# A change to a kernel

A Trainium2 kernel in Tile. Each change is traced through the code before it is run; then its result is given, and at the end why.

## The inputs

The reference program's inputs, by name, type and shape:

~~~text
L0_attn_a_x: float32 [8, 512, 256]
L0_attn_a_W_q: float32 [256, 256]
L0_attn_a_W_k: float32 [256, 256]
L0_attn_a_W_v: float32 [256, 256]
L0_attn_b_q_w: float32 [16, 64, 256]
L0_attn_b_q_b: float32 [16, 1, 64]
L0_attn_b_k_w: float32 [16, 64, 256]
L0_attn_b_k_b: float32 [16, 1, 64]
L0_attn_b_v_w: float32 [16, 64, 256]
L0_attn_b_v_b: float32 [16, 1, 64]
L0_attn_b_l_w: float32 [256, 1024]
L0_attn_b_l_b: float32 [1, 256]
L0_ffn_W_r: float32 [256, 256]
L0_ffn_W_k: float32 [256, 256]
L0_ffn_W_v: float32 [256, 256]
L0_ffn_mu_r: float32 [256]
L0_ffn_mu_k: float32 [256]
~~~

## The kernel

This version passes the check below.

~~~python
from contextlib import ExitStack
import concourse.bass as bass
import concourse.tile as tile
from concourse import mybir
from concourse._compat import with_exitstack
from concourse.masks import make_identity
F32 = mybir.dt.float32
AF = mybir.ActivationFunctionType
ALU = mybir.AluOpType
AX = mybir.AxisListType
P = 128
B, S, D = 8, 512, 256
H, HD = 16, 64
NT = S // P
KC = D // P
NP = H // 2
LN_EPS = 1e-5
NORM_EPS = 1e-12
@with_exitstack
def kernel_body(ctx: ExitStack, tc: tile.TileContext, a: dict, out: bass.AP):
    nc = tc.nc
    const = ctx.enter_context(tc.tile_pool(name="const", bufs=1))
    res = ctx.enter_context(tc.tile_pool(name="res", bufs=4))
    one = ctx.enter_context(tc.tile_pool(name="one", bufs=1))
    two = ctx.enter_context(tc.tile_pool(name="two", bufs=2))
    small = ctx.enter_context(tc.tile_pool(name="small", bufs=4))
    vpool = ctx.enter_context(tc.tile_pool(name="vpool", bufs=3))
    epool = ctx.enter_context(tc.tile_pool(name="epool", bufs=6))
    cpool = ctx.enter_context(tc.tile_pool(name="cpool", bufs=9))
    ps_sc = ctx.enter_context(tc.tile_pool(name="ps_sc", bufs=2, space=bass.MemoryType.PSUM))
    ps_cx = ctx.enter_context(tc.tile_pool(name="ps_cx", bufs=1, space=bass.MemoryType.PSUM))
    ps_mm = ctx.enter_context(tc.tile_pool(name="ps_mm", bufs=3, space=bass.MemoryType.PSUM))
    x = {}
    def load_x(b):
        x[b] = res.tile([P, NT, D], F32, tag="x", name=f"x_{b}")
        nc.sync.dma_start(out=x[b], in_=a["x"][b].rearrange("(t p) d -> p t d", p=P))
    def weight(name, shape, queue):
        t = const.tile(shape, F32, tag=name, name=name)
        queue.dma_start(out=t, in_=a[name])
        return t
    load_x(0)
    wkv = weight("wkv", [P, KC, 2 * D], nc.scalar)
    wq = weight("wq", [P, KC, D], nc.sync)
    mu = weight("mu", [P, 2, KC], nc.gpsimd)
    fr = weight("fr", [P, KC, D], nc.scalar)
    fk = weight("fk", [P, KC, D], nc.sync)
    fv = weight("fv", [P, KC, D], nc.scalar)
    qb = weight("qb", [P, NP], nc.gpsimd)
    kb = weight("kb", [P, NP], nc.gpsimd)
    vb = const.tile([P, H * HD], F32, tag="vb", name="vb")
    nc.gpsimd.dma_start(out=vb, in_=a["vb"].partition_broadcast(P))
    lb = const.tile([P, 1, D], F32, tag="lb", name="lb")
    nc.gpsimd.dma_start(out=lb[:, 0, :], in_=a["lb"].partition_broadcast(P))
    av = weight("av", [P, KC, H * HD], nc.sync)
    ak = weight("ak", [P, KC, H * HD], nc.scalar)
    aq = weight("aq", [P, KC, H * HD], nc.sync)
    load_x(1)
    al = weight("al", [P, NP, D], nc.scalar)
    ident = const.tile([P, P], F32, tag="ident", name="ident")
    make_identity(nc, ident)
    mean_s = const.tile([P, P], F32, tag="mean_s", name="mean_s")
    nc.gpsimd.memset(mean_s, 1.0 / S)
    neg_half = const.tile([P, 2 * NT], F32, tag="neg_half", name="neg_half")
    nc.gpsimd.memset(neg_half, -0.5)
    qb8 = const.tile([P, NP], F32, tag="qb8", name="qb8")
    nc.vector.tensor_scalar(qb8, qb, HD**-0.5, None, ALU.mult)
    def bank(name):
        return ps_mm.tile([P, 512], F32, tag="mm", name=name)
    def normed_t(src, name, dst, at):
        mv = small.tile([P, NT, 2], F32, tag="mv", name=f"mv_{name}")
        for t in range(NT):
            st = small.tile([P, 6], F32, tag="st", name=f"st_{name}_{t}")
            nc.vector.bn_stats(st, src[:, t, :])
            nc.vector.bn_aggr(mv[:, t, :], st)
        rstd = small.tile([P, NT], F32, tag="rstd", name=f"rstd_{name}")
        nc.gpsimd.tensor_scalar(rstd, mv[:, :, 1], LN_EPS, 1.0, ALU.add, ALU.mult)
        nc.gpsimd.tensor_tensor(rstd, rstd, neg_half[:, :NT], ALU.pow)
        yield
        xn = one.tile([P, NT, D], F32, tag="xn", name=f"xn_{name}")
        for t in range(NT):
            nc.vector.tensor_scalar(
                xn[:, t, :], src[:, t, :], mv[:, t, 0:1], rstd[:, t : t + 1],
                ALU.subtract, ALU.mult,
            )
        yield
        for kc in range(KC):
            ps = bank(f"tr_{name}_{kc}")
            for t in range(NT):
                nc.tensor.transpose(
                    ps[:, t * P : (t + 1) * P], xn[:, t, kc * P : (kc + 1) * P], ident
                )
            if kc % 2 == 0:
                nc.scalar.copy(dst[:, kc, at : at + S], ps)
            else:
                nc.vector.tensor_copy(dst[:, kc, at : at + S], ps)
        yield
    def rows(name, lhs, rhs, tp):
        ps = bank(name)
        for u in range(2):
            t = 2 * tp + u
            n = len(lhs)
            for i in range(n):
                nc.tensor.matmul(
                    ps[:, u * D : (u + 1) * D],
                    lhsT=lhs[i][:, t * P : (t + 1) * P],
                    rhs=rhs[:, i, :],
                    start=(i == 0),
                    stop=(i == n - 1),
                )
        return ps
    def ffn(xb, name):
        xp = one.tile([P, KC, S + 1], F32, tag="xp", name=f"xp_{name}")
        nc.gpsimd.memset(xp[:, :, 0:1], 0.0)
        yield from normed_t(xb, name, xp, 1)
        xr = one.tile([P, KC, S], F32, tag="xr", name=f"xr_{name}")
        xk = one.tile([P, KC, S], F32, tag="xk", name=f"xk_{name}")
        nc.gpsimd.tensor_tensor(xr, xp[:, :, 1 : S + 1], xp[:, :, 0:S], ALU.subtract)
        for i, dst in ((1, xk), (0, xr)):
            for kc in range(KC):
                nc.vector.scalar_tensor_tensor(
                    dst[:, kc, :], xr[:, kc, :], mu[:, i, kc : kc + 1], xp[:, kc, 0:S],
                    ALU.mult, ALU.add,
                )
        yield
        r = two.tile([P, NT, D], F32, tag="er", name=f"r_{name}")
        for tp in range(NT // 2):
            ps = rows(f"r_{name}_{tp}", [xr[:, kc, :] for kc in range(KC)], fr, tp)
            rt = r[:, 2 * tp : 2 * tp + 2, :].rearrange("p t d -> p (t d)")
            nc.scalar.activation(rt, ps, AF.Exp, scale=-1.0)
            nc.gpsimd.tensor_scalar(rt, rt, 1.0, 1.0, ALU.add, ALU.mult)
            nc.vector.reciprocal(rt, rt)
            yield
        ka = two.tile([P, KC, S], F32, tag="ka", name=f"ka_{name}")
        for dc in range(KC):
            ps = bank(f"k_{name}_{dc}")
            for kc in range(KC):
                nc.tensor.matmul(
                    ps, lhsT=fk[:, kc, dc * P : (dc + 1) * P], rhs=xk[:, kc, :],
                    start=(kc == 0), stop=(kc == KC - 1),
                )
            rl = two.tile([P, S], F32, tag="rl", name=f"rl_{name}_{dc}")
            nc.scalar.activation(rl, ps, AF.Relu)
            nc.vector.tensor_mul(ka[:, dc, :], ps, rl)
            yield
        for tp in range(NT // 2):
            ps = rows(f"o_{name}_{tp}", [ka[:, kc, :] for kc in range(KC)], fv, tp)
            rt = r[:, 2 * tp : 2 * tp + 2, :].rearrange("p t d -> p (t d)")
            xt = xb[:, 2 * tp : 2 * tp + 2, :].rearrange("p t d -> p (t d)")
            nc.vector.tensor_mul(rt, ps, rt)
            nc.gpsimd.tensor_tensor(xt, xt, rt, ALU.add)
            yield
    xta, vh = {}, {}
    def front(b):
        xb = x[b]
        xt = two.tile([P, KC, S], F32, tag="xt", name=f"xt_{b}")
        yield from normed_t(xb, f"a{b}", xt, 0)
        ss = small.tile([P, 2, NT], F32, tag="ss", name=f"ss_{b}")
        kv = two.tile([P, NT, D], F32, tag="ka", name=f"kv_{b}")
        qs = two.tile([P, NT, D], F32, tag="er", name=f"qs_{b}")
        for t in range(NT):
            ps = bank(f"kv_{b}_{t}")
            for kc in range(KC):
                nc.tensor.matmul(
                    ps, lhsT=xt[:, kc, t * P : (t + 1) * P], rhs=wkv[:, kc, :],
                    start=(kc == 0), stop=(kc == KC - 1),
                )
            vs = two.tile([P, D], F32, tag="av", name=f"av_{b}_{t}")
            nc.scalar.copy(vs, ps[:, D:])
            sq = two.tile([P, D], F32, tag="sq", name=f"sqk_{b}_{t}")
            nc.scalar.activation(sq, ps[:, :D], AF.Square, accum_out=ss[:, 0, t : t + 1])
            nc.vector.tensor_mul(kv[:, t, :], ps[:, :D], vs)
            yield
        for tp in range(NT // 2):
            ps = rows(f"q_{b}_{tp}", [xt[:, kc, :] for kc in range(KC)], wq, tp)
            for u in range(2):
                t = 2 * tp + u
                sq = two.tile([P, D], F32, tag="sq", name=f"sqq_{b}_{t}")
                nc.scalar.activation(
                    sq, ps[:, u * D : (u + 1) * D], AF.Square, accum_out=ss[:, 1, t : t + 1]
                )
            nc.scalar.copy(qs[:, 2 * tp : 2 * tp + 2, :].rearrange("p t d -> p (t d)"), ps)
            yield
        rn = small.tile([P, 2, NT], F32, tag="rn", name=f"rn_{b}")
        nc.gpsimd.tensor_scalar(rn, ss, NORM_EPS**2, 1.0, ALU.max, ALU.mult)
        rnf = rn.rearrange("p a t -> p (a t)")
        nc.gpsimd.tensor_tensor(rnf, rnf, neg_half, ALU.pow)
        yield
        ps = bank(f"gf_{b}")
        for t in range(NT):
            mk = two.tile([P, P], F32, tag="mk", name=f"mk_{b}_{t}")
            nc.vector.tensor_scalar(mk, mean_s, rn[:, 0, t : t + 1], None, ALU.mult)
            nc.tensor.matmul(
                ps[:, :D], lhsT=mk, rhs=kv[:, t, :], start=(t == 0), stop=(t == NT - 1)
            )
        gf = two.tile([P, D], F32, tag="gf", name=f"gf_{b}")
        nc.scalar.copy(gf, ps[:, :D])
        yield
        for t in range(NT):
            nc.vector.scalar_tensor_tensor(
                qs[:, t, :], qs[:, t, :], rn[:, 1, t : t + 1], gf, ALU.mult, ALU.mult
            )
        nc.gpsimd.tensor_tensor(xb, xb, qs, ALU.add)
        yield
        yield from ffn(xb, f"f{b}")
        xta[b] = two.tile([P, KC, S], F32, tag="xt", name=f"xta_{b}")
        yield from normed_t(xb, f"n{b}", xta[b], 0)
        nc.gpsimd.tensor_tensor(xb, xb, lb.to_broadcast([P, NT, D]), ALU.add)
        for half in range(2):
            v = vpool.tile([P, NT, 512], F32, tag="v", name=f"v_{b}_{half}")
            vh[b, half] = v
            cols = slice(half * 512, half * 512 + 512)
            for t in range(NT):
                ps = bank(f"v_{b}_{half}_{t}")
                for kc in range(KC):
                    nc.tensor.matmul(
                        ps, lhsT=xta[b][:, kc, t * P : (t + 1) * P], rhs=av[:, kc, cols],
                        start=(kc == 0), stop=(kc == KC - 1),
                    )
                nc.vector.tensor_tensor(v[:, t, :], ps, vb[:, cols], ALU.add)
                if t % 2:
                    yield
    ctxt = {}
    def tail(b):
        xb = x[b]
        for tp in range(NT // 2):
            ps = rows(f"y_{b}_{tp}", [ctxt[b, p] for p in range(NP)], al, tp)
            xt = xb[:, 2 * tp : 2 * tp + 2, :].rearrange("p t d -> p (t d)")
            nc.vector.tensor_tensor(xt, ps, xt, ALU.add)
            yield
        yield from ffn(xb, f"g{b}")
        nc.sync.dma_start(out=out[b].rearrange("(t p) d -> p t d", p=P), in_=xb)
    qk, es, sums, vsc, cps = {}, {}, {}, {}, {}
    def project(g):
        b, p = divmod(g, NP)
        cols = slice(p * P, (p + 1) * P)
        kt = two.tile([P, S], F32, tag="kt", name=f"kt_{g}")
        qt = two.tile([P, S], F32, tag="qt", name=f"qt_{g}")
        for w, dst in ((ak, kt), (aq, qt)):
            ps = bank(f"qk_{g}")
            for kc in range(KC):
                nc.tensor.matmul(
                    ps, lhsT=w[:, kc, cols], rhs=xta[b][:, kc, :],
                    start=(kc == 0), stop=(kc == KC - 1),
                )
            if dst is kt:
                nc.vector.tensor_scalar(kt, ps, kb[:, p : p + 1], None, ALU.add)
            else:
                nc.scalar.activation(
                    qt, ps, AF.Identity, bias=qb8[:, p : p + 1], scale=HD**-0.5
                )
            yield
        qk[g] = (kt, qt)
    def scores(g, c):
        kt, qt = qk[g]
        if c == 0:
            sums[g] = small.tile([P, NT, 2], F32, tag="sums", name=f"sums_{g}")
        ps = ps_sc.tile([P, 2, S], F32, tag="sc", name=f"sc_{g}_{c}")
        for j in range(2):
            hs = slice(j * HD, (j + 1) * HD)
            nc.tensor.matmul(
                ps[:, j, :], lhsT=kt[hs, c * P : (c + 1) * P], rhs=qt[hs, :],
                start=True, stop=True,
            )
        nm = small.tile([P, 2], F32, tag="nm", name=f"nm_{g}_{c}")
        nc.vector.tensor_reduce(nm, ps, AX.X, ALU.max, negate=True)
        e = epool.tile([P, 2, S], F32, tag="e", name=f"e_{g}_{c}")
        for j in range(2):
            nc.scalar.activation(
                e[:, j, :], ps[:, j, :], AF.Exp, bias=nm[:, j : j + 1],
                accum_out=sums[g][:, c, j : j + 1],
            )
        es[g, c] = e
    def scale_v(g):
        b, p = divmod(g, NP)
        rs = small.tile([P, NT, 2], F32, tag="rs", name=f"rs_{g}")
        nc.vector.reciprocal(rs, sums[g])
        vs = two.tile([P, NT, 2, HD], F32, tag="vs", name=f"vs_{g}")
        cols = slice((p % 4) * P, (p % 4 + 1) * P)
        nc.gpsimd.tensor_tensor(
            vs,
            vh[b, p // 4][:, :, cols].rearrange("p t (j d) -> p t j d", j=2),
            rs.unsqueeze(3).to_broadcast([P, NT, 2, HD]),
            ALU.mult,
        )
        vsc[g] = vs
    def context(g, c):
        if c == 0:
            cps[g] = ps_cx.tile([P, S], F32, tag="cx", name=f"cx_{g}")
        for j in range(2):
            nc.tensor.matmul(
                cps[g][j * HD : (j + 1) * HD, :], lhsT=vsc[g][:, c, j, :],
                rhs=es[g, c][:, j, :], start=(c == 0), stop=(c == NT - 1),
            )
        if c == NT - 1:
            b, p = divmod(g, NP)
            ctxt[b, p] = cpool.tile([P, S], F32, tag="ctx", name=f"ctx_{g}")
            nc.scalar.copy(ctxt[b, p], cps[g])
    def drain(steps):
        for _ in steps:
            pass
    def background(b):
        if b > 0:
            yield from tail(b - 1)
        if b + 1 < B:
            yield from front(b + 1)
    drain(front(0))
    drain(project(0))
    for c in range(NT):
        scores(0, c)
    drain(project(1))
    scale_v(0)
    STEPS = 41
    SLOTS = 6 * NT
    for b in range(B):
        if b + 2 < B:
            load_x(b + 2)
        fill = background(b)
        done = 0
        for p in range(NP):
            g = b * NP + p
            ahead = project(g + 2) if g + 2 < B * NP else iter(())
            if p == 6:
                drain(fill)
            for c in range(NT):
                if g + 1 < B * NP:
                    scores(g + 1, c)
                context(g, c)
                next(ahead, None)
                while done * SLOTS < STEPS * (p * NT + c + 1):
                    next(fill, None)
                    done += 1
            drain(ahead)
            if g + 1 < B * NP:
                scale_v(g + 1)
        drain(fill)
    drain(tail(B - 1))
def kernel(**inputs):
    import numpy as np
    import concourse.bacc as bacc
    from concourse.bass_utils import run_bass_kernel_spmd
    i = {k: np.asarray(v) for k, v in inputs.items()}
    def chunks(w):
        return np.ascontiguousarray(w.reshape(-1, P, w.shape[1]).transpose(1, 0, 2))
    def per_row(v):
        return np.ascontiguousarray(v.reshape(-1, P).T)
    A, F, T = "L0_attn_a_", "L0_ffn_", "L0_attn_b_"
    heads = {k: i[T + k + "_w"].reshape(H * HD, D).T for k in "qkv"}
    arrays = {
        "x": np.ascontiguousarray(i[A + "x"]),
        "wkv": chunks(np.concatenate([i[A + "W_k"].T, i[A + "W_v"].T], axis=1)),
        "wq": chunks(i[A + "W_q"].T),
        "fr": chunks(i[F + "W_r"].T),
        "fk": chunks(i[F + "W_k"].T),
        "fv": chunks(i[F + "W_v"].T),
        "mu": np.ascontiguousarray(
            np.stack([per_row(i[F + "mu_r"]), per_row(i[F + "mu_k"])], axis=1)
        ),
        "aq": chunks(heads["q"]),
        "ak": chunks(heads["k"]),
        "av": chunks(heads["v"]),
        "qb": per_row(i[T + "q_b"]),
        "kb": per_row(i[T + "k_b"]),
        "vb": np.ascontiguousarray(i[T + "v_b"].reshape(-1)),
        "al": chunks(i[T + "l_w"].T),
        "lb": np.ascontiguousarray(i[T + "l_b"].reshape(-1)),
    }
    nc = bacc.Bacc("TRN2", target_bir_lowering=False, num_devices=1)
    args = {
        k: nc.dram_tensor(f"in_{k}", v.shape, mybir.dt.from_np(v.dtype), kind="ExternalInput").ap()
        for k, v in arrays.items()
    }
    out = nc.dram_tensor("out_0", (B, S, D), F32, kind="ExternalOutput").ap()
    with tile.TileContext(nc) as tc:
        kernel_body(tc, args, out)
    r = run_bass_kernel_spmd(nc, [{f"in_{k}": v for k, v in arrays.items()}], core_ids=[0])
    return r.results[0]["out_0"]
~~~

## The check

Each version is built for the chip and then run in the instruction-level simulator with its race detector on. The run must end, and the outputs must be finite and agree with the reference within bounds. A version can fail by a data race, a semaphore race, a deadlock, NaN or inf, wrong values, a read of memory that it has not written, or a refusal by the build. The simulator fills memory that was never written with NaN and refuses most reads of bytes that still belong to an earlier tile. Tile gives a tile its slot at its first write; tiles of one tag take their slots in the order in which the code first writes them, while other ready work may be reordered; a deadlock over slots is found when the kernel is built.

## Change 1, to the kernel above

~~~diff
--- before.py
+++ after.py
@@ -14,8 +14,56 @@
 NT = S // P
 KC = D // P
 NP = H // 2
+PB = 2 * NP
 LN_EPS = 1e-5
 NORM_EPS = 1e-12
+BANK = 1.72
+ATT = 3.8
+class Steps:
+    def __init__(self, gen, due, now):
+        self.gen, self.due = gen, due
+        self.advance(now)
+    def advance(self, now):
+        step = next(self.gen, None)
+        self.live = step is not None
+        if self.live:
+            self.cost, wait, self.gate = step
+            self.ready = now + wait
+class Order:
+    def __init__(self):
+        self.chains, self.now, self.period = [], 0.0, -1
+    def add(self, gen, due):
+        self.chains.append(Steps(gen, due, self.now))
+    def run(self, c):
+        self.now = max(self.now, c.ready) + c.cost
+        c.advance(self.now)
+        if not c.live:
+            self.chains.remove(c)
+    def able(self):
+        a = [c for c in self.chains if c.ready <= self.now and c.gate <= self.period]
+        return min(a, key=lambda c: c.due) if a else None
+    def fill(self, budget, most=99):
+        start = self.now
+        while most:
+            c = self.able()
+            if c is None or (c.cost and self.now - start + c.cost / 2 > budget):
+                break
+            most -= c.cost > 0
+            self.run(c)
+        return self.now - start
+    def until(self, period):
+        while True:
+            late = [c for c in self.chains if c.due < period]
+            if not late:
+                return
+            c = self.able()
+            if c is None or c not in late:
+                c = min(late, key=lambda c: (c.ready, c.due))
+            self.run(c)
+    def finish(self):
+        self.period = 10**6
+        while self.chains:
+            self.run(self.able() or min(self.chains, key=lambda c: c.ready))
 @with_exitstack
 def kernel_body(ctx: ExitStack, tc: tile.TileContext, a: dict, out: bass.AP):
     nc = tc.nc
@@ -24,38 +72,45 @@
     one = ctx.enter_context(tc.tile_pool(name="one", bufs=1))
     two = ctx.enter_context(tc.tile_pool(name="two", bufs=2))
     small = ctx.enter_context(tc.tile_pool(name="small", bufs=4))
-    vpool = ctx.enter_context(tc.tile_pool(name="vpool", bufs=3))
     epool = ctx.enter_context(tc.tile_pool(name="epool", bufs=6))
-    cpool = ctx.enter_context(tc.tile_pool(name="cpool", bufs=9))
+    cpool = ctx.enter_context(tc.tile_pool(name="cpool", bufs=8))
     ps_sc = ctx.enter_context(tc.tile_pool(name="ps_sc", bufs=2, space=bass.MemoryType.PSUM))
     ps_cx = ctx.enter_context(tc.tile_pool(name="ps_cx", bufs=1, space=bass.MemoryType.PSUM))
     ps_mm = ctx.enter_context(tc.tile_pool(name="ps_mm", bufs=3, space=bass.MemoryType.PSUM))
+    ctx.enter_context(tc.manual_schedule())
     x = {}
-    def load_x(b):
+    def load_x(b, split=False):
         x[b] = res.tile([P, NT, D], F32, tag="x", name=f"x_{b}")
-        nc.sync.dma_start(out=x[b], in_=a["x"][b].rearrange("(t p) d -> p t d", p=P))
+        rows = a["x"][b].rearrange("(t p) d -> p t d", p=P)
+        if split:
+            for t in range(NT):
+                nc.sync.dma_start(out=x[b][:, t, :], in_=rows[:, t, :])
+        else:
+            nc.sync.dma_start(out=x[b], in_=rows)
     def weight(name, shape, queue):
         t = const.tile(shape, F32, tag=name, name=name)
         queue.dma_start(out=t, in_=a[name])
         return t
-    load_x(0)
+    load_x(0, split=True)
     wkv = weight("wkv", [P, KC, 2 * D], nc.scalar)
-    wq = weight("wq", [P, KC, D], nc.sync)
+    wq = weight("wq", [P, KC, D], nc.scalar)
     mu = weight("mu", [P, 2, KC], nc.gpsimd)
+    fk = weight("fk", [P, KC, D], nc.sync)
     fr = weight("fr", [P, KC, D], nc.scalar)
-    fk = weight("fk", [P, KC, D], nc.sync)
-    fv = weight("fv", [P, KC, D], nc.scalar)
+    fv = weight("fv", [P, KC, D], nc.sync)
     qb = weight("qb", [P, NP], nc.gpsimd)
     kb = weight("kb", [P, NP], nc.gpsimd)
+    ak = weight("ak", [P, KC, H * HD], nc.scalar)
+    aq = weight("aq", [P, KC, H * HD], nc.sync)
+    load_x(1)
+    av = weight("av", [P, KC, H * HD], nc.scalar)
     vb = const.tile([P, H * HD], F32, tag="vb", name="vb")
     nc.gpsimd.dma_start(out=vb, in_=a["vb"].partition_broadcast(P))
     lb = const.tile([P, 1, D], F32, tag="lb", name="lb")
     nc.gpsimd.dma_start(out=lb[:, 0, :], in_=a["lb"].partition_broadcast(P))
-    av = weight("av", [P, KC, H * HD], nc.sync)
-    ak = weight("ak", [P, KC, H * HD], nc.scalar)
-    aq = weight("aq", [P, KC, H * HD], nc.sync)
-    load_x(1)
-    al = weight("al", [P, NP, D], nc.scalar)
+    al = weight("al", [P, NP, D], nc.sync)
+    load_x(2)
+    load_x(3)
     ident = const.tile([P, P], F32, tag="ident", name="ident")
     make_identity(nc, ident)
     mean_s = const.tile([P, P], F32, tag="mean_s", name="mean_s")
@@ -64,9 +119,11 @@
     nc.gpsimd.memset(neg_half, -0.5)
     qb8 = const.tile([P, NP], F32, tag="qb8", name="qb8")
     nc.vector.tensor_scalar(qb8, qb, HD**-0.5, None, ALU.mult)
+    order = Order()
     def bank(name):
         return ps_mm.tile([P, 512], F32, tag="mm", name=name)
-    def normed_t(src, name, dst, at):
+    def normed_t(src, name, dst, at, wait):
+        yield 0, wait, 0
         mv = small.tile([P, NT, 2], F32, tag="mv", name=f"mv_{name}")
         for t in range(NT):
             st = small.tile([P, 6], F32, tag="st", name=f"st_{name}_{t}")
@@ -75,14 +132,14 @@
         rstd = small.tile([P, NT], F32, tag="rstd", name=f"rstd_{name}")
         nc.gpsimd.tensor_scalar(rstd, mv[:, :, 1], LN_EPS, 1.0, ALU.add, ALU.mult)
         nc.gpsimd.tensor_tensor(rstd, rstd, neg_half[:, :NT], ALU.pow)
-        yield
-        xn = one.tile([P, NT, D], F32, tag="xn", name=f"xn_{name}")
+        yield 0, 4.6, 0
+        xn = one.tile([P, NT, D], F32, tag=f"xn{name[0] == 'g'}", name=f"xn_{name}")
         for t in range(NT):
             nc.vector.tensor_scalar(
                 xn[:, t, :], src[:, t, :], mv[:, t, 0:1], rstd[:, t : t + 1],
                 ALU.subtract, ALU.mult,
             )
-        yield
+        yield 1.1, 2.0, 0
         for kc in range(KC):
             ps = bank(f"tr_{name}_{kc}")
             for t in range(NT):
@@ -93,45 +150,42 @@
                 nc.scalar.copy(dst[:, kc, at : at + S], ps)
             else:
                 nc.vector.tensor_copy(dst[:, kc, at : at + S], ps)
-        yield
     def rows(name, lhs, rhs, tp):
         ps = bank(name)
+        n = len(lhs)
         for u in range(2):
             t = 2 * tp + u
-            n = len(lhs)
             for i in range(n):
                 nc.tensor.matmul(
                     ps[:, u * D : (u + 1) * D],
                     lhsT=lhs[i][:, t * P : (t + 1) * P],
-                    rhs=rhs[:, i, :],
+                    rhs=rhs[i],
                     start=(i == 0),
                     stop=(i == n - 1),
                 )
         return ps
-    def ffn(xb, name):
-        xp = one.tile([P, KC, S + 1], F32, tag="xp", name=f"xp_{name}")
+    def chunks_of(w):
+        return [w[:, kc, :] for kc in range(KC)]
+    def ffn(xb, name, wait):
+        xp = one.tile([P, KC, S + 1], F32, tag=f"xp{name[0]}", name=f"xp_{name}")
         nc.gpsimd.memset(xp[:, :, 0:1], 0.0)
-        yield from normed_t(xb, name, xp, 1)
-        xr = one.tile([P, KC, S], F32, tag="xr", name=f"xr_{name}")
-        xk = one.tile([P, KC, S], F32, tag="xk", name=f"xk_{name}")
-        nc.gpsimd.tensor_tensor(xr, xp[:, :, 1 : S + 1], xp[:, :, 0:S], ALU.subtract)
+        yield from normed_t(xb, name, xp, 1, wait)
+        xr = one.tile([P, KC, S], F32, tag=f"xr{name[0]}", name=f"xr_{name}")
+        xk = one.tile([P, KC, S], F32, tag=f"xk{name[0]}", name=f"xk_{name}")
+        for kc in range(KC):
+            nc.gpsimd.tensor_tensor(
+                xr[:, kc, :], xp[:, kc, 1 : S + 1], xp[:, kc, 0:S], ALU.subtract
+            )
+        yield 0, 2.2, 0
         for i, dst in ((1, xk), (0, xr)):
             for kc in range(KC):
                 nc.vector.scalar_tensor_tensor(
                     dst[:, kc, :], xr[:, kc, :], mu[:, i, kc : kc + 1], xp[:, kc, 0:S],
                     ALU.mult, ALU.add,
                 )
-        yield
-        r = two.tile([P, NT, D], F32, tag="er", name=f"r_{name}")
-        for tp in range(NT // 2):
-            ps = rows(f"r_{name}_{tp}", [xr[:, kc, :] for kc in range(KC)], fr, tp)
-            rt = r[:, 2 * tp : 2 * tp + 2, :].rearrange("p t d -> p (t d)")
-            nc.scalar.activation(rt, ps, AF.Exp, scale=-1.0)
-            nc.gpsimd.tensor_scalar(rt, rt, 1.0, 1.0, ALU.add, ALU.mult)
-            nc.vector.reciprocal(rt, rt)
-            yield
-        ka = two.tile([P, KC, S], F32, tag="ka", name=f"ka_{name}")
+        ka = one.tile([P, KC, S], F32, tag=f"ka{name[0]}", name=f"ka_{name}")
         for dc in range(KC):
+            yield BANK, 1.9 * (dc == 0), 0
             ps = bank(f"k_{name}_{dc}")
             for kc in range(KC):
                 nc.tensor.matmul(
@@ -140,24 +194,30 @@
                 )
             rl = two.tile([P, S], F32, tag="rl", name=f"rl_{name}_{dc}")
             nc.scalar.activation(rl, ps, AF.Relu)
-            nc.vector.tensor_mul(ka[:, dc, :], ps, rl)
-            yield
+            nc.vector.scalar_tensor_tensor(ka[:, dc, :], ps, 0.5, rl, ALU.mult, ALU.mult)
+        r = one.tile([P, NT, D], F32, tag=f"r{name[0]}", name=f"r_{name}")
         for tp in range(NT // 2):
-            ps = rows(f"o_{name}_{tp}", [ka[:, kc, :] for kc in range(KC)], fv, tp)
+            yield BANK, 0, 0
+            ps = rows(f"r_{name}_{tp}", chunks_of(xr), chunks_of(fr), tp)
+            rt = r[:, 2 * tp : 2 * tp + 2, :].rearrange("p t d -> p (t d)")
+            nc.scalar.activation(rt, ps, AF.Tanh, scale=0.5)
+        for tp in range(NT // 2):
+            yield BANK, 0, 0
+            ps = rows(f"o_{name}_{tp}", chunks_of(ka), chunks_of(fv), tp)
             rt = r[:, 2 * tp : 2 * tp + 2, :].rearrange("p t d -> p (t d)")
             xt = xb[:, 2 * tp : 2 * tp + 2, :].rearrange("p t d -> p (t d)")
-            nc.vector.tensor_mul(rt, ps, rt)
+            nc.vector.scalar_tensor_tensor(rt, rt, 1.0, ps, ALU.add, ALU.mult)
             nc.gpsimd.tensor_tensor(xt, xt, rt, ALU.add)
-            yield
     xta, vh = {}, {}
     def front(b):
         xb = x[b]
-        xt = two.tile([P, KC, S], F32, tag="xt", name=f"xt_{b}")
-        yield from normed_t(xb, f"a{b}", xt, 0)
+        xt = one.tile([P, KC, S], F32, tag="xt", name=f"xt_{b}")
+        yield from normed_t(xb, f"a{b}", xt, 0, 0)
         ss = small.tile([P, 2, NT], F32, tag="ss", name=f"ss_{b}")
-        kv = two.tile([P, NT, D], F32, tag="ka", name=f"kv_{b}")
-        qs = two.tile([P, NT, D], F32, tag="er", name=f"qs_{b}")
+        kv = one.tile([P, NT, D], F32, tag="kaf", name=f"kv_{b}")
+        qs = one.tile([P, NT, D], F32, tag="rf", name=f"qs_{b}")
         for t in range(NT):
+            yield BANK, 1.2 * (t == 0), 0
             ps = bank(f"kv_{b}_{t}")
             for kc in range(KC):
                 nc.tensor.matmul(
@@ -169,9 +229,9 @@
             sq = two.tile([P, D], F32, tag="sq", name=f"sqk_{b}_{t}")
             nc.scalar.activation(sq, ps[:, :D], AF.Square, accum_out=ss[:, 0, t : t + 1])
             nc.vector.tensor_mul(kv[:, t, :], ps[:, :D], vs)
-            yield
         for tp in range(NT // 2):
-            ps = rows(f"q_{b}_{tp}", [xt[:, kc, :] for kc in range(KC)], wq, tp)
+            yield BANK, 0, 0
+            ps = rows(f"q_{b}_{tp}", chunks_of(xt), chunks_of(wq), tp)
             for u in range(2):
                 t = 2 * tp + u
                 sq = two.tile([P, D], F32, tag="sq", name=f"sqq_{b}_{t}")
@@ -179,79 +239,88 @@
                     sq, ps[:, u * D : (u + 1) * D], AF.Square, accum_out=ss[:, 1, t : t + 1]
                 )
             nc.scalar.copy(qs[:, 2 * tp : 2 * tp + 2, :].rearrange("p t d -> p (t d)"), ps)
-            yield
         rn = small.tile([P, 2, NT], F32, tag="rn", name=f"rn_{b}")
         nc.gpsimd.tensor_scalar(rn, ss, NORM_EPS**2, 1.0, ALU.max, ALU.mult)
         rnf = rn.rearrange("p a t -> p (a t)")
         nc.gpsimd.tensor_tensor(rnf, rnf, neg_half, ALU.pow)
-        yield
+        yield 0, 5.0, 0
+        nc.vector.tensor_scalar(kv[:, 0, :], kv[:, 0, :], rn[:, 0, 0:1], None, ALU.mult)
+        for t in range(1, NT):
+            nc.vector.scalar_tensor_tensor(
+                kv[:, 0, :], kv[:, t, :], rn[:, 0, t : t + 1], kv[:, 0, :], ALU.mult, ALU.add
+            )
+        yield 0.43, 2.2, 0
         ps = bank(f"gf_{b}")
-        for t in range(NT):
-            mk = two.tile([P, P], F32, tag="mk", name=f"mk_{b}_{t}")
-            nc.vector.tensor_scalar(mk, mean_s, rn[:, 0, t : t + 1], None, ALU.mult)
-            nc.tensor.matmul(
-                ps[:, :D], lhsT=mk, rhs=kv[:, t, :], start=(t == 0), stop=(t == NT - 1)
-            )
+        nc.tensor.matmul(ps[:, :D], lhsT=mean_s, rhs=kv[:, 0, :], start=True, stop=True)
         gf = two.tile([P, D], F32, tag="gf", name=f"gf_{b}")
         nc.scalar.copy(gf, ps[:, :D])
-        yield
+        yield 0, 1.0, 0
         for t in range(NT):
             nc.vector.scalar_tensor_tensor(
                 qs[:, t, :], qs[:, t, :], rn[:, 1, t : t + 1], gf, ALU.mult, ALU.mult
             )
-        nc.gpsimd.tensor_tensor(xb, xb, qs, ALU.add)
-        yield
-        yield from ffn(xb, f"f{b}")
-        xta[b] = two.tile([P, KC, S], F32, tag="xt", name=f"xta_{b}")
-        yield from normed_t(xb, f"n{b}", xta[b], 0)
+        for tp in range(NT // 2):
+            nc.gpsimd.tensor_tensor(
+                xb[:, 2 * tp : 2 * tp + 2, :], xb[:, 2 * tp : 2 * tp + 2, :],
+                qs[:, 2 * tp : 2 * tp + 2, :], ALU.add,
+            )
+        yield from ffn(xb, f"f{b}", 4.5)
+        xta[b] = two.tile([P, KC, S], F32, tag="xta", name=f"xta_{b}")
+        gen = normed_t(xb, f"n{b}", xta[b], 0, 3.0)
+        for i, (cost, wait, _) in enumerate(gen):
+            yield cost, wait, PB * (b - 1) - 2 if i == 2 else 0
         nc.gpsimd.tensor_tensor(xb, xb, lb.to_broadcast([P, NT, D]), ALU.add)
-        for half in range(2):
-            v = vpool.tile([P, NT, 512], F32, tag="v", name=f"v_{b}_{half}")
-            vh[b, half] = v
-            cols = slice(half * 512, half * 512 + 512)
-            for t in range(NT):
-                ps = bank(f"v_{b}_{half}_{t}")
-                for kc in range(KC):
-                    nc.tensor.matmul(
-                        ps, lhsT=xta[b][:, kc, t * P : (t + 1) * P], rhs=av[:, kc, cols],
-                        start=(kc == 0), stop=(kc == KC - 1),
-                    )
-                nc.vector.tensor_tensor(v[:, t, :], ps, vb[:, cols], ALU.add)
-                if t % 2:
-                    yield
+        order.add(values(b, 0), PB * b)
+        order.add(values(b, 1), PB * b + 7)
+    def values(b, half):
+        cols = slice(half * 512, half * 512 + 512)
+        for t in range(NT):
+            yield BANK, 1.5 * (t == 0), PB * (b - 1) + 8 + 8 * half
+            if t == 0:
+                vh[b, half] = one.tile([P, NT, 512], F32, tag=f"v{half}", name=f"v_{b}_{half}")
+            ps = bank(f"v_{b}_{half}_{t}")
+            for kc in range(KC):
+                nc.tensor.matmul(
+                    ps, lhsT=xta[b][:, kc, t * P : (t + 1) * P], rhs=av[:, kc, cols],
+                    start=(kc == 0), stop=(kc == KC - 1),
+                )
+            nc.vector.tensor_tensor(vh[b, half][:, t, :], ps, vb[:, cols], ALU.add)
     ctxt = {}
     def tail(b):
         xb = x[b]
-        for tp in range(NT // 2):
-            ps = rows(f"y_{b}_{tp}", [ctxt[b, p] for p in range(NP)], al, tp)
-            xt = xb[:, 2 * tp : 2 * tp + 2, :].rearrange("p t d -> p (t d)")
-            nc.vector.tensor_tensor(xt, ps, xt, ALU.add)
-            yield
-        yield from ffn(xb, f"g{b}")
+        for half in range(2):
+            pairs = range(half * NP // 2, (half + 1) * NP // 2)
+            for tp in range(NT // 2):
+                yield 2 * BANK, 1.0, PB * b + 10 + 8 * half
+                ps = rows(
+                    f"y_{b}_{half}_{tp}", [ctxt[b, p] for p in pairs],
+                    [al[:, p, :] for p in pairs], tp,
+                )
+                xt = xb[:, 2 * tp : 2 * tp + 2, :].rearrange("p t d -> p (t d)")
+                nc.vector.tensor_tensor(xt, ps, xt, ALU.add)
+        yield from ffn(xb, f"g{b}", 1.5)
         nc.sync.dma_start(out=out[b].rearrange("(t p) d -> p t d", p=P), in_=xb)
+        if b + 4 < B:
+            load_x(b + 4)
     qk, es, sums, vsc, cps = {}, {}, {}, {}, {}
-    def project(g):
+    def project(g, which):
         b, p = divmod(g, NP)
-        cols = slice(p * P, (p + 1) * P)
-        kt = two.tile([P, S], F32, tag="kt", name=f"kt_{g}")
-        qt = two.tile([P, S], F32, tag="qt", name=f"qt_{g}")
-        for w, dst in ((ak, kt), (aq, qt)):
-            ps = bank(f"qk_{g}")
-            for kc in range(KC):
-                nc.tensor.matmul(
-                    ps, lhsT=w[:, kc, cols], rhs=xta[b][:, kc, :],
-                    start=(kc == 0), stop=(kc == KC - 1),
-                )
-            if dst is kt:
-                nc.vector.tensor_scalar(kt, ps, kb[:, p : p + 1], None, ALU.add)
-            else:
-                nc.scalar.activation(
-                    qt, ps, AF.Identity, bias=qb8[:, p : p + 1], scale=HD**-0.5
-                )
-            yield
-        qk[g] = (kt, qt)
+        w, dst = ((ak, "kt"), (aq, "qt"))[which]
+        dst = two.tile([P, S], F32, tag=dst, name=f"{dst}_{g}")
+        ps = bank(f"qk_{g}_{which}")
+        for kc in range(KC):
+            nc.tensor.matmul(
+                ps, lhsT=w[:, kc, p * P : (p + 1) * P], rhs=xta[b][:, kc, :],
+                start=(kc == 0), stop=(kc == KC - 1),
+            )
+        if which == 0:
+            nc.vector.tensor_scalar(dst, ps, kb[:, p : p + 1], None, ALU.add)
+        else:
+            nc.scalar.activation(dst, ps, AF.Identity, bias=qb8[:, p : p + 1], scale=HD**-0.5)
+        qk[g, which] = dst
+        order.now += BANK
     def scores(g, c):
-        kt, qt = qk[g]
+        kt, qt = qk[g, 0], qk[g, 1]
         if c == 0:
             sums[g] = small.tile([P, NT, 2], F32, tag="sums", name=f"sums_{g}")
         ps = ps_sc.tile([P, 2, S], F32, tag="sc", name=f"sc_{g}_{c}")
@@ -295,45 +364,40 @@
             b, p = divmod(g, NP)
             ctxt[b, p] = cpool.tile([P, S], F32, tag="ctx", name=f"ctx_{g}")
             nc.scalar.copy(ctxt[b, p], cps[g])
-    def drain(steps):
-        for _ in steps:
-            pass
-    def background(b):
-        if b > 0:
-            yield from tail(b - 1)
-        if b + 1 < B:
-            yield from front(b + 1)
-    drain(front(0))
-    drain(project(0))
-    for c in range(NT):
-        scores(0, c)
-    drain(project(1))
-    scale_v(0)
-    STEPS = 41
-    SLOTS = 6 * NT
-    for b in range(B):
-        if b + 2 < B:
-            load_x(b + 2)
-        fill = background(b)
-        done = 0
-        for p in range(NP):
-            g = b * NP + p
-            ahead = project(g + 2) if g + 2 < B * NP else iter(())
-            if p == 6:
-                drain(fill)
-            for c in range(NT):
-                if g + 1 < B * NP:
-                    scores(g + 1, c)
-                context(g, c)
-                next(ahead, None)
-                while done * SLOTS < STEPS * (p * NT + c + 1):
-                    next(fill, None)
-                    done += 1
-            drain(ahead)
-            if g + 1 < B * NP:
-                scale_v(g + 1)
-        drain(fill)
-    drain(tail(B - 1))
+    N = B * PB
+    order.add(front(0), -1)
+    order.until(0)
+    project(0, 0)
+    project(0, 1)
+    FRONT = 1.1 * 3 + BANK * 20 + 0.43
+    TAIL = 8 * BANK + 1.1 + 6 * BANK
+    left = (B - 1) * FRONT + 8 * BANK + (B - 1) * TAIL - 4 * BANK
+    for s in range(N + 2):
+        order.period = s
+        b, i = divmod(s, PB)
+        g, half = divmod(s, 2)
+        if i == 0:
+            if b + 1 < B:
+                order.add(front(b + 1), PB * (b + 1) - 3)
+        if i == 10 and b < B:
+            order.add(tail(b), PB * (b + 2) + 4)
+        order.until(s)
+        if s < N:
+            for c in (2 * half, 2 * half + 1):
+                scores(g, c)
+        if s >= 2:
+            for c in (2 * half, 2 * half + 1):
+                context(g - 1, c)
+        order.now += ATT
+        if s < N and g + 1 < B * NP:
+            project(g + 1, half)
+        budget = left / max(N - s, 1)
+        done = order.fill(budget, most=1)
+        if half and s < N:
+            scale_v(g)
+        done += order.fill(budget - done)
+        left -= done
+    order.finish()
 def kernel(**inputs):
     import numpy as np
     import concourse.bacc as bacc
~~~

### Trace

1. The diff, hunk by hunk.
   - Constants plus `Steps` and `Order`: Python-time ordering only.
   - Pools: `vpool` gone, `cpool` 9 to 8, `manual_schedule()` entered.
   - Loads: x[0] split by t, x[1..3] preloaded, weight queues permuted.
   - `normed_t` and `ffn`: tags split f/g, Exp plus reciprocal replaced by Tanh.
   - `front`: `kv` summed in place, one matmul for `gf`, `xt` and `xta` separate.
   - `values`: tags v0 and v1, one slot each.
   - `tail`: y split into two halves of four pairs, reload of x[b+4].
   - `project` takes `which`. The main loop becomes 130 periods.

2. Space, in bytes per partition.
   - const: 4096 + 8192 + 24576 + 8192 + 4096 + 1024 + 512 + 512 + about 160 = 51360.
   - res: 16384.
   - one: xn 8192, xp about 8256, xr/xk/ka/r 32768, xt 4096, v 16384 = 69696.
   - two: rl 4096, av 2048, sq 2048, gf 2048, xta 8192, kt 4096, qt 4096, vs 4096 = 30720.
   - epool 24576, cpool 16384, small about 1024.
   - The sum is 210144. The Trainium skill's page on SBUF gives about 208 KiB usable. It fits with about 2,700 to spare.
   - PSUM: 4 + 1 + 3 = 8 banks, unchanged.

3. Arithmetic. sigmoid(z) = 0.5(1 + tanh(z/2)). `AF.Tanh, scale=0.5` gives the tanh, `ALU.add` of 1.0 then `mult` by `ps` gives (1+tanh)·o, and the 0.5 sits in `ka` = 0.5·k·relu(k), linear through `fv`. Correct. `gf`: the row scale rn moves from `mean_s` to kv before the token sum, so adding four scaled chunks and multiplying by `mean_s` once is equal. The y halves add into `xt` separately, pairs 0..3 and 4..7. Equal.

4. Operands. `scalar_tensor_tensor(ka, ps, 0.5, rl)` and `(rt, rt, 1.0, ps)` each have one PSUM tensor, within the page's limit of one. The new GpSimd adds touch only SBUF. In-place `kv[:, 0, :]` uses identical input and output patterns.

5. Could Python read a name not yet set? `project(g+1, 0)` at s=2g first needs xta[b+1] at s=16(b+1)-2. The front is due 16(b+1)-3, and `until(s)` runs every chain with due < s. Set in time. vh[b,0] is first read by `scale_v(8b)` at s=16b+1, due 16b: forced. vh[b,1] is read at 16b+9, due 16b+7: forced at 16b+8. `add` inside a running generator only reaches the first yield of `values`; no `values` code runs early.

6. Slots under code order. Does any new tile's first write precede a last read of the old one?
   - e: period s writes indices 2s and 2s+1, needing 2s-5 released; context at s-1 reads up to 2(s-3)+1 = 2s-5. Exact fit.
   - kt/qt: project(g+1) at s=2g and 2g+1 needs scores(g-1), done at 2g-1.
   - vs: scale_v(g) at 2g+1 needs context(g-2), done at 2g-1.
   - v0: the last reader of b-1 is at 16(b-1)+7, gate 16(b-1)+8. v1: reader at 16(b-1)+15, gate 16b.
   - xta[b] takes xta[b-2]'s slot; its last project is at 16(b-1)-3, gate 16(b-1)-2, and its values are forced earlier.
   - x[b+4] is loaded once tail(b) is done, by 16b+37; front(b+4) starts at 16b+48.

7. The one-slot f tags. front(b+1) is added at 16b and front(b) is finished by 16b-2, so they never overlap. `kaf` and `rf` pass from kv/qs to ka/r inside one chain, after the last read.

8. The one-slot g tags. tail(b) lives until 16b+37 at most, and tail(b+1) can pass its last y (gate 16b+34) into the `xpg` memset. An overlap needs tail(b) still before its last `xp` read at 34..36. tail(b) then has the earliest due, and tail(b+1) ranks behind `values` and `front`. Not excluded by a line, but narrow. In `finish`, tail(7) is gated at 130 and tail(6) ranks first; from 117 on there is no front work, so tail(6) should be past its normalising steps.

9. ctx, 8 slots. ctx of pair 8(b+1) is written in `context(g, 3)` at s=16b+19 and reuses ctx[b,0]. Its readers are the first-half y steps, gate 16b+10. So both must be emitted in periods 16b+10 to 16b+18, while the tail's due is 16b+36: no `until` forces this. If missed, the ACT copy waits for a PE matmul placed later in order, and the scores behind it wait for ACT: deadlock. The second half must come in 16b+18..26.

10. Does the budget reach them? `left` = 7·38.13 + 13.76 + 7·25.18 − 6.88, about 450, or 3.52 per period. In batch 0 the values and front(1) take about 45 of 56, so the first half of tail(0) fits. Steady demand is about 63 per batch against 56, which looks like a growing lag.

11. A correction to step 10: work run in `until` is not subtracted from `left`. The front is bound by latency: its waits (4.6, 2.0, 1.2, 5.0, 2.2, 1.0, 4.5, 4.6, 2.0, 2.2, 1.9, 3.0, 4.6, 2.0) spread it over roughly 19 fills, and values(b,1) takes the first two. Only about 12 fit before `until(16b+14)`, which then runs some 6 to 11 units outside the budget. That covers the deficit of 7. During the waits `able()` hands fills to tail(b-1), which should end near relative period 12. tail(b) can then run its two first-half steps around 12, 13 and 18, before 19. The second half falls in the waits of the next front. The margin is a few periods, and a hand estimate cannot fix each fill.

12. Same-engine order and DMA. The four split x loads write disjoint slices, and Tile adds the waits. The output store is traced before `load_x(b + 4)` writes the slot, so the release covers it. PSUM groups in `rows` stay sequential within a bank; context halves lie in different quadrants.

13. Weighing. Values, space, operand rules and most slot reuse close by lines. The riskiest access is the write of `ctxt[b, p]` into eight slots, closed only by the gates at 10 and 18 and the wait-filling in `fill`, with no forcing line. The estimate puts the y steps in time, so a pass is forecast; the alternative is a slot deadlock found at the build.

Verdict before the run: it passes the check (chance of passing: 66 in 100).

### Result

The version deadlocked.

~~~text
DeadlockException: Deadlock detected!
Tile ctx_16_2086 (needed by I-2087, InstTensorCopy from kernel.py::366) is waiting for a slot of tag 'ctx' of pool 'cpool' (bufs=8); all of that tag's slots are held by ctx_10_1487, ctx_11_1582, ctx_12_1679, ctx_13_1783, ctx_14_1911, ctx_15_1995, ctx_8_1273, ctx_9_1374.
If the tiles on a line above must be live at the same time, raise bufs= for their tag or give some of them another tag.
  line 437, in kernel: with tile.TileContext(nc) as tc:
~~~

## Trying a fix

Step 9 found it: ctx_16 is written at s=35, and ctx_8 to ctx_11 wait for both y_1_0 steps, which nothing forces because `tail(1)` is due 52. Each y half needs its own due, before s=16b+19 and 16b+27. Step 8's unforced g-tag reuse is mended too.

~~~diff
--- before.py
+++ after.py
@@ -287,16 +287,22 @@
             nc.vector.tensor_tensor(vh[b, half][:, t, :], ps, vb[:, cols], ALU.add)
     ctxt = {}
+    def outputs(b, half):
+        xb = x[b]
+        pairs = range(half * NP // 2, (half + 1) * NP // 2)
+        for tp in range(NT // 2):
+            yield 2 * BANK, 1.0, PB * b + 10 + 8 * half
+            ps = rows(
+                f"y_{b}_{half}_{tp}", [ctxt[b, p] for p in pairs],
+                [al[:, p, :] for p in pairs], tp,
+            )
+            xt = xb[:, 2 * tp : 2 * tp + 2, :].rearrange("p t d -> p (t d)")
+            nc.vector.tensor_tensor(xt, ps, xt, ALU.add)
+        if half == 0:
+            order.add(outputs(b, 1), PB * b + 26)
+        else:
+            order.add(tail(b), PB * (b + 2) + 4)
     def tail(b):
         xb = x[b]
-        for half in range(2):
-            pairs = range(half * NP // 2, (half + 1) * NP // 2)
-            for tp in range(NT // 2):
-                yield 2 * BANK, 1.0, PB * b + 10 + 8 * half
-                ps = rows(
-                    f"y_{b}_{half}_{tp}", [ctxt[b, p] for p in pairs],
-                    [al[:, p, :] for p in pairs], tp,
-                )
-                xt = xb[:, 2 * tp : 2 * tp + 2, :].rearrange("p t d -> p (t d)")
-                nc.vector.tensor_tensor(xt, ps, xt, ALU.add)
+        yield 0, 0, PB * b + 21
         yield from ffn(xb, f"g{b}", 1.5)
         nc.sync.dma_start(out=out[b].rearrange("(t p) d -> p t d", p=P), in_=xb)
@@ -381,5 +387,5 @@
                 order.add(front(b + 1), PB * (b + 1) - 3)
         if i == 10 and b < B:
-            order.add(tail(b), PB * (b + 2) + 4)
+            order.add(outputs(b, 0), PB * b + 18)
         order.until(s)
         if s < N:
@@ -398,4 +404,5 @@
         done += order.fill(budget - done)
         left -= done
+    order.until(N + 5)
     order.finish()
 def kernel(**inputs):
~~~

`until(16b+19)` and `until(16b+27)` now emit the y halves before ctx slots 0 and 4 are rewritten. The gate 16b+21 starts ffn g{b} only after `tail(b-1)`, due 16b+20, and `until(N + 5)` finishes `tail(6)` before the last ffn. Slots and space totals stay as they were. The halves still run in sequence ahead of their ffn. What remains is a fault beyond period 35 or in the values, which the deadlock hid. Chance of passing: 88 in 100.

The patched version passed the check.

The run confirms that the full `ctx` slots are cured; it was not run on a chip. "nothing forces" holds only up to period 52: `until(53)` would have forced `tail(1)`, too late for 35. The gate `PB * b + 21` and `until(N + 5)` were not tested alone, so their need is not proven. They give up the freedom for one batch's last ffn to start beside the earlier batch's. The change's other parts stay.

## Why change 1 failed

The deciding rule comes from the code: `until` forces only chains with `c.due < period`, and a gate only holds a step back. Where the main loop writes a tile and a chain reads it last, the lines therefore assure the slot's reuse only where that reader's due is below the period that rewrites the slot; with a later due, only `fill` can bring the reader in time. The message supplies the full slots. The passing kernel had nine slots, and its `background` ran `tail(b - 1)` ahead of the next front.

On a chip. The build stops while the instructions are being ordered, so no program exists and nothing reaches a chip.

The trace in hindsight. Step 9 had the right reading, with "no `until` forces this". Step 11 argued it away: `tail(b-1)` "should end near relative period 12", and tail(b) "can then run its two first-half steps around 12, 13 and 18". Those placements were guessed, with no run of `fill` by hand, although step 10 had counted about 63 units of demand per batch against 56. For batch 1, listing the dues in periods 26 to 34 shows `tail(1)` last: `tail(0)` (36), `front(2)` (29), `values(2, 0)` (32), `values(2, 1)` (39) and `front(3)` (45) all outrank it while they are live and ready.

Step 13 then counted the gates at 10 and 18 and the wait-filling in `fill` as closing the reuse, though it saw "no forcing line"; a gate sets only the earliest period. Step 10's fit for batch 0 was consistent with the result, since no tile of batch 0 is among the slot holders. The failure is at batch 1, the first batch whose tail competes with an earlier tail; that the lag of step 10 had built up by then is an inference.

Step 8's possible overlap on the one-slot g tags was also left open as "narrow". The patched version closes it by lines, but no run showed that it occurs. The space sum of step 2 recounts to 210144.

To carry over. When a fixed issue order is driven by deadlines and a cost budget, compare each chain's forced period with the period in which a tile's slot must be reused. A reader forced only after that period is a likely deadlock unless a step-by-step run of the budget, past the first batch, shows it in time.
